# A change to a kernel

A Trainium2 kernel in Tile for eight cores. Each change is traced through the code before it is run; then its result is given, and at the end why.

## The inputs

From the reference program:

~~~python
kernel_name = 'mk_xattn_ffn_d1_seqx_r2_a7e938'
~~~

The reference program's inputs, by name, type and shape, before any split over the cores:

~~~text
x: bfloat16 [8, 1024, 512]
ctx_1024: bfloat16 [8, 64, 512]
L0_xattn_Wq: bfloat16 [512, 512]
L0_xattn_bq: bfloat16 [512]
L0_xattn_Wk: bfloat16 [512, 512]
L0_xattn_bk: bfloat16 [512]
L0_xattn_Wv: bfloat16 [512, 512]
L0_xattn_bv: bfloat16 [512]
L0_xattn_Wo: bfloat16 [512, 512]
L0_xattn_bo: bfloat16 [512]
L0_ffn_w_freq_real: bfloat16 [512, 512]
L0_ffn_w_freq_imag: bfloat16 [512, 512]
L0_ffn_bias: bfloat16 [512]
~~~

## The kernel

This version passes the check below.

~~~python
import ml_dtypes
import numpy as np
from concourse import bass, mybir
from concourse.libnrt import ArmIdentity, get_fabric
BF = mybir.dt.bfloat16
F32 = mybir.dt.float32
ET = mybir.EngineType
AF = mybir.ActivationFunctionType
OP = mybir.AluOpType
D = 512
ISQ = 1.0 / float(np.sqrt(32.0))
WS = ("Wq", "Wk", "Wv", "Wo")
PE_COL = 1.0 / 1950
R_LO, R_HI = 1e-30, 1e20
XN_ENG = {"DVE": 0.33}
def input_shard_spec():
    return {"L0_xattn_" + k: (("core_a", "core_b"), "hbm") for k in WS}
def rank0_of(arm):
    base = arm.logical - arm.logical % 8
    for k in range(128):
        a = ArmIdentity(k, n=128)
        if a.logical == base:
            return a.pa
def dft_tables():
    n = np.arange(D)
    ang = 2.0 * np.pi * (np.outer(n, n) % D) / D
    c, s = np.cos(ang), np.sin(ang)
    c1, s1 = c.copy(), s.copy()
    c1[0], s1[0] = 0.0, 0.0
    f1 = np.zeros((8, 128, 4, 192))
    for r in range(8):
        rows = np.array([t * 128 + 16 * r + i for t in range(4) for i in range(16)])
        blk = np.concatenate([c1[:, rows], s1[:, rows], -c1[:, rows]], axis=1)
        f1[r] = blk.reshape(4, 128, 192).transpose(1, 0, 2)
    f2 = np.concatenate([c[:, 0:257], s[:, 1:256]], axis=1).reshape(4, 128, D).transpose(1, 0, 2) / D
    return f1.astype(ml_dtypes.bfloat16), f2.astype(ml_dtypes.bfloat16)
class Op:
    def __init__(self, name, engs, fn, deps=(), prio=0.0, ready=0.0, alloc=None, uses=()):
        self.name, self.engs, self.fn, self.prio, self.ready = name, engs, fn, prio, ready
        self.deps, self.alloc, self.uses = list(deps), alloc, list(uses)
CHUNKS = [(0, 2), (2, 2), (4, 1), (5, 1), (6, 1), (7, 1)]
ORDER = """
    warm0 wWq wWk st0 wWqe:A wWv wWke:A st1 wWo rs00 warm1 wWve:D rs01 wWoe:D xn0 warm2 loads bW xn1 xT0 tWq st3 bq
    xT1 ctx xT1e:A xT0e:D tWk bqe ctxe0 st2 q01 ctxe1 rs1 q00 tWv qe01:D xn3 k xn2 qe00:A tWo xT3 ke0 xT2 ke1 v
    xT2e:D xT3e:A tW s02 ve1 s00 ex02 q11 ve0 ex00 s01 qe11:A s03 q10 ex03 ex01 s13 s12 qe10:A xb1 av1 A0 nm1 ex12
    s10 ex13 s11 A1 xb3 ex10 av0 ex11 st4 aT1 A2 xb5 aT1e:D A3 rs2 st5 wo1 Ae:A xn4 xb6 rs3 nm0 xT4 M xT4e:A xn5 xb2
    re1 xT5 av3 Me xT5e:A q20 rb1 xb7 x1T1 q31 nm3 aT0 q30 Mall qe31:D qe20:A aT3 x1T1e:D aT0e:A av2 qe30:D s20
    aT3e:A xc1 s32 nm2 s30 ex20 wo3 ex30 st7 ex32 aT2 q21 re3 aT2e:A xb0 f10 rs5 xc3 st6 qe21:A x1T3 xb4 rb3 wo2 xn7
    fi10 xT7 x1T3e:A re2 s22 xT7e:A av5 f30 xc2 rs4 nm5 rb2 q50 fi30 q51 ex22 xn6 aT5 qe50:D qe51:A x1T2 aT5e:D av4
    s50 x1T2e:A nm4 s52 ex50 wo5 ex52 aT4 re5 av7 aT4e:A f20 xc5 rb5 nm7 x1T5 wo4 fi20 x1T5e:A aT7 re4 f50 aT7e:A
    xc4 rb4 x1T4 fi50 wo7 x1T4e:D xT6 re7 f40 xT6e:A xc7 rb7 q40 fi40 q41 qe40:D x1T7 qe41:A wo0 x1T7e:D s40 re0 s42
    ex40 f70 xc0 ex42 x1T0 fi70 f7256 rb0 x1T0e:D av6 fi7256 f00 nm6 guard aT6 aT6e:A fi00 wo6 re6 xc6 x1T6 rb6
    x1T6e:D f6256 f60 fi6256 fi60
"""
def kernel(tc, ins, outs):
    nc = tc.nc
    out = outs[0]
    x = ins["x"]
    ctx = ins["ctx_1024"]
    fab = get_fabric()
    f1_np, f2_np = dft_tables()
    ident_d = nc.inline_tensor(np.eye(128).astype(ml_dtypes.bfloat16), name="ident_c")
    f1_d = nc.inline_tensor(f1_np.reshape(8, 128, 768), name="f1_c")
    f2_d = nc.inline_tensor(f2_np.reshape(128, 2048), name="f2_c")
    pid = nc.partition_id([ET.SP])
    with (
        tc.sbuf_pool(name="const", bufs=1) as cp,
        tc.sbuf_pool(name="work", bufs=4) as wp,
        tc.sbuf_pool(name="slow", bufs=1) as zp,
        tc.psum_pool(name="psm", bufs=6) as psm,
        tc.psum_pool(name="psa", bufs=1) as psa,
    ):
        ident = cp.tile([128, 128], BF, name="ident")
        wn = {k: cp.tile([128, 256], BF, name=f"n{k}") for k in WS}
        ws = {k: cp.tile([128, 2, 128], BF, name=f"s{k}") for k in WS}
        ctxn = cp.tile([64, D], BF, name="ctxn")
        xp = [cp.tile([128, 1, D], BF, name=f"x{j}") for j in range(2)]
        xp += [cp.tile([128, 2, D], BF, name=f"xp{c}") for c in range(1, 4)]
        xt = [xp[0][:, 0, :], xp[1][:, 0, :]] + [xp[2 + c][:, u, :] for c in range(3) for u in range(2)]
        wr = cp.tile([128, 4, D], BF, name="wr")
        wi = cp.tile([128, 4, D], BF, name="wi")
        f1 = cp.tile([128, 4, 192], BF, name="f1")
        f2 = cp.tile([128, 4, D], BF, name="f2")
        brow = {k: cp.tile([1, D], BF, name="b" + k) for k in ("bq",)}
        bbc = {k: cp.tile([128, D], BF, name="b" + k) for k in ("bv", "bo", "fb")}
        def wload(eng, k):
            eng.dma_start(out=wn[k][:], in_=ins["L0_xattn_" + k][:, :])
        def xload(eng, i):
            n = 1 if i < 2 else 2
            j = i if i < 2 else 2 * (i - 1)
            eng.dma_start(out=xp[i][:], in_=x[bass.ds(pid, 1), j * 128:(j + n) * 128, :].rearrange("a (c p) i -> p (a c) i", p=128))
        def row(nm):
            return ins[nm][:].rearrange("(a n) -> a n", a=1)
        nc.scalar.dma_start(out=ident[:], in_=ident_d[:, :])
        wload(nc.scalar, "Wq")
        wload(nc.scalar, "Wk")
        wload(nc.gpsimd, "Wv")
        wload(nc.gpsimd, "Wo")
        for k in ("bq",):
            nc.gpsimd.dma_start(out=brow[k][:], in_=row("L0_xattn_" + k))
        xload(nc.sync, 0)
        xload(nc.sync, 1)
        nc.sync.dma_start(out=ctxn[:], in_=ctx[bass.ds(pid, 1), :, :].rearrange("a k d -> k (a d)"))
        xload(nc.sync, 2)
        def late_loads(e):
            def load(out, in_):
                d = nc.sync.dma_start(out=out, in_=in_)
                for k in WS:
                    tc.add_manual_dep(d.ins, evac[k].ins.name,
                                      mybir.DependencyInfo(mybir.DependencyClass.Sync, mybir.DependencyReason.DATA),
                                      reason="the weights go first")
            def fl(t, name):
                load(t[:], ins[name][:, :].rearrange("(c p) i -> p c i", p=128))
            def xl(i):
                j = 2 * (i - 1)
                load(xp[i][:], x[bass.ds(pid, 1), j * 128:(j + 2) * 128, :].rearrange("a (c p) i -> p (a c) i", p=128))
            load(bbc["bv"][:], row("L0_xattn_bv").to_broadcast([128, D]))
            load(f1[:].rearrange("p a b -> p (a b)"), f1_d[bass.ds(pid, 1), :, :].rearrange("a p f -> p (a f)"))
            fl(wr, "L0_ffn_w_freq_real")
            fl(wi, "L0_ffn_w_freq_imag")
            load(bbc["bo"][:], row("L0_xattn_bo").to_broadcast([128, D]))
            load(f2[:].rearrange("p a b -> p (a b)"), f2_d[:, :])
            xl(3)
            load(bbc["fb"][:], row("L0_ffn_bias").to_broadcast([128, D]))
            xl(4)
        nc.scalar.preload_act_table_set("natural_log_exp_and_others")
        eps = cp.tile([128, 1], F32, name="eps")
        nc.gpsimd.memset(eps[:], 1e-5)
        ones = cp.tile([1, 128], BF, name="ones")
        nc.gpsimd.memset(ones[:], 1.0)
        junk = cp.tile([128, D], BF, name="junk")
        warm = cp.tile([128, D], BF, name="warm")
        nc.vector.memset(warm[:], 0.0)
        kbd = cp.tile([128, 4, 2, 128], BF, name="kbd")
        nc.vector.memset(kbd[:], 0.0)
        vbd = cp.tile([128, 8, 66], BF, name="vbd")
        nc.vector.memset(vbd[:], 0.0)
        nc.vector.memset(vbd[0:64, :, 32:33], 1.0)
        nc.vector.memset(vbd[64:128, :, 65:66], 1.0)
        Mall = cp.tile([128, 4, D], BF, name="Mall")
        mine = cp.tile([64, D], BF, name="mine")
        stage = [cp.tile([128, D], BF, name=f"st{j}") for j in range(8)]
        land = cp.tile([128, 7, 8, D], BF, name="land")
        xb = [cp.tile([128, D], BF, name=f"xb{j}") for j in range(8)]
        wT = {k: cp.tile([128, 4, 2, 2, 128], BF, name="t" + k) for k in WS}
        ctxT = cp.tile([128, 4, 2, 64], BF, name="ctxT")
        bqc = cp.tile([128, 4], F32, name="bqc")
        AT = cp.tile([128, 4, 128], BF, name="AT")
        ps, sb, evac = {}, {}, {}
        ops = []
        def new(pool, key, shape, dt):
            if pool == "psa":
                ps[key] = psa.tile(shape, dt, name="psa_t")
                return ps[key]
            n = int(np.prod(shape[1:]))
            ap = psm.tile([128, D], F32, name="psm_t")[:]
            if dt == BF:
                ap = ap.bitcast(BF)
            ap = ap[0:shape[0], 0:n]
            if len(shape) == 3:
                ap = ap.rearrange("p (a b) -> p a b", a=shape[1])
            ps[key] = ap
            return ap
        def add(name, engs, cost, fn, deps=(), prio=0.0, ready=0.0, alloc=None, uses=()):
            if isinstance(engs, str):
                engs = {engs: cost}
            if alloc:
                alloc = (alloc, name)
                uses = [name] + list(uses)
            ops.append(Op(name, engs, fn, deps, prio, ready, alloc, uses))
        def move(e, o, i):
            return nc.vector.tensor_copy(o, i) if e == "DVE" else nc.scalar.copy(o, i)
        EVB = {"DVE": 0.34, "ACT": 0.48}
        def transpose_op(name, rows, dst, deps, prio, ready=0.0, cols=128):
            def pe(e):
                t = new("psm", name, [128, 4, cols], BF)
                for i, r in enumerate(rows()):
                    nc.tensor.transpose(t[:, i, :], r, ident[0:cols, 0:cols])
            add(name, "PE", cols * 4 * PE_COL, pe, deps, prio, ready, alloc="psm")
            add(name + "e", EVB, 0, lambda e: move(e, dst(), ps[name][:]), [name], prio, uses=[name])
        def warm_pe(e, n=6):
            t = new("psm", "warm0", [128, D], F32) if n == 6 else ps["warm0"]
            for _ in range(n):
                nc.tensor.matmul(t, lhsT=warm[:, 0:128], rhs=warm[:], start=True, stop=True)
        add("warm0", "PE", 2.7, warm_pe, [], -20, 0.4, alloc="psm")
        add("warm1", "PE", 1.0, lambda e: warm_pe(e, 4), ["wWo"], -20, uses=["warm0"])
        add("warm2", "PE", 0.45, lambda e: warm_pe(e, 2), ["wWo"], -20, uses=["warm0"])
        for w, k in enumerate(WS):
            def w_pe(e, k=k):
                t = new("psm", "w" + k, [128, 2, 128], BF)
                for i in range(2):
                    nc.tensor.transpose(t[:, i, :], wn[k][:, i * 128:(i + 1) * 128], ident[:])
            add("w" + k, "PE", 0.22, w_pe, [], ready=(3.1, 3.3, 3.8, 4.4)[w], alloc="psm")
            add("w" + k + "e", {"DVE": .22, "ACT": .33}, 0,
                lambda e, k=k: evac.__setitem__(k, move(e, ws[k][:], ps["w" + k])), ["w" + k], uses=["w" + k])
        def w_bcast(e):
            with tc.collective(replica_groups=[list(range(8))], shared_outs=[wT[k][:] for k in WS], sems=4) as cc:
                incs = [cc.remote_dma_broadcast_einops(wT[k][:].rearrange("p a b t o -> p (a b) (t o)"),
                                                       ws[k][:].rearrange("p t o -> p (t o)"), remote_sem=cc.sems[n],
                                                       repeat="R p f -> S p R f") for n, k in enumerate(WS)]
                for n, k in enumerate(WS):
                    cc.wait_inc(cc.sems[n], incs[n], acquire=[wT[k][:]])
        add("bW", "POOL", 0.2, w_bcast, ["w" + k + "e" for k in WS])
        for n, k in enumerate(WS):
            add("t" + k, "DMA", 1.45 if n else 1.2, lambda e: None, ["t" + WS[n - 1] if n else "bW"])
        add("loads", "SP", 0.0, late_loads, ["w" + k + "e" for k in WS])
        add("tW", "POOL", 0.1, lambda e: None, ["tWo"])
        def ctx_pe(e):
            t = new("psm", "ctx", [128, 4, 64], BF)
            for i in range(4):
                nc.tensor.transpose(t[:, i, :], ctxn[:, i * 128:(i + 1) * 128], ident[0:64, 0:64])
        add("ctx", "PE", 0.22, ctx_pe, [], -8.4, 4.8, alloc="psm")
        add("ctxe0", {"ACT": .28}, 0, lambda e: move(e, ctxT[:, :, 0, :], ps["ctx"][:]), ["ctx"], -9, uses=["ctx"])
        add("ctxe1", {"ACT": .28}, 0, lambda e: move(e, ctxT[:, :, 1, :], ps["ctx"][:]), ["ctx"], -9, uses=["ctx"])
        def bq_pe(e):
            t = new("psm", "bq", [128, 4], F32)
            for i in range(4):
                nc.tensor.matmul(t[:, i:i + 1], lhsT=brow["bq"][:, i * 128:(i + 1) * 128], rhs=ones[:, 0:1],
                                 start=True, stop=True)
        add("bq", "PE", 0.18, bq_pe, [], -8.4, 4.8, alloc="psm")
        add("bqe", "DVE", 0.1, lambda e: nc.vector.tensor_copy(bqc[:], ps["bq"][:]), ["bq"], -9, uses=["bq"])
        def k_pe(e):
            t = new("psm", "k", [128, 4, 64], F32)
            for o in range(4):
                for i in range(4):
                    nc.tensor.matmul(t[:, o, :], lhsT=wT["Wk"][:, o, i // 2, i % 2, :], rhs=ctxT[:, i, 0, :],
                                     start=(i == 0), stop=(i == 3))
        def k_evac(hs):
            def fn(e):
                for h in hs:
                    dst = kbd[32 * h:32 * h + 32, :, h // 2, (h % 2) * 64:(h % 2) * 64 + 64]
                    src = ps["k"][32 * h:32 * h + 32, :, :]
                    if e == "ACT":
                        nc.scalar.mul(dst, src, ISQ)
                    else:
                        nc.vector.tensor_scalar(dst, src, ISQ, None, OP.mult)
            return fn
        add("k", "PE", 0.6, k_pe, ["ctxe0"] + ["tWk"], -7, alloc="psm")
        add("ke0", "DVE", 0.7, k_evac((0, 2)), ["k"], -7, uses=["k"])
        add("ke1", "ACT", 0.75, k_evac((1, 3)), ["k"], -7, uses=["k"])
        def v_pe(e):
            t = new("psm", "v", [128, D], F32)
            for i in range(4):
                nc.tensor.matmul(t[:], lhsT=ctxT[:, i, :, :].rearrange("p a k -> p (a k)"), rhs=wT["Wv"][:, :, i // 2, i % 2, :],
                                 start=(i == 0), stop=(i == 3))
        def v_evac(h):
            def half(t, p):
                return t[p].rearrange("p (u a d) -> p u a d", u=8, a=2)[:, :, h, :]
            p = slice(64 * h, 64 * h + 64)
            nc.vector.tensor_tensor(vbd[p, :, 33 * h:33 * h + 32], half(ps["v"], p), half(bbc["bv"], p), OP.add)
        add("v", "PE", 2048 * PE_COL, v_pe, ["ctxe0", "ctxe1"] + ["tWv"], 5, alloc="psm")
        for h in range(2):
            add(f"ve{h}", "DVE", 0.35, lambda e, h=h: v_evac(h), ["v"], 5, 11.5, uses=["v"])
        def spec1(k):
            def fn(e):
                if k == 0:
                    new("psm", "A0", [128, 4, 128], F32)
                for d in range(4):
                    nc.tensor.matmul(ps["A0"][:, k, :], lhsT=wr[:, d, k * 128:(k + 1) * 128], rhs=f1[:, d, 0:128],
                                     start=(d == 0), stop=False)
                for d in range(4):
                    nc.tensor.matmul(ps["A0"][:, k, :], lhsT=wi[:, d, k * 128:(k + 1) * 128], rhs=f1[:, d, 64:192],
                                     start=False, stop=(d == 3))
            return fn
        for k in range(4):
            add(f"A{k}", "PE", 1024 * PE_COL, spec1(k), [f"A{k - 1}"] if k else [], 6 + .1 * k, 15.1,
                alloc=None if k else "psm", uses=[] if not k else ["A0"])
        add("Ae", {"DVE": .6, "ACT": .48}, 0, lambda e: move(e, AT[:], ps["A0"][:]), ["A3"], 6, uses=["A0"])
        def spec2(e):
            t = new("psm", "M", [64, D], F32)
            for a, (lo, hi) in enumerate(((0, 257), (257, 512))):
                for k in range(4):
                    nc.tensor.matmul(t[:, lo:hi], lhsT=AT[:, k, a * 64:(a + 1) * 64], rhs=f2[:, k, lo:hi],
                                     start=(k == 0), stop=(k == 3))
        qs = cp.tile([64, 256], F32, name="qs")
        def spec_e(e):
            p = ps["M"]
            nc.vector.tensor_copy(qs[:, 0:255], p[:, 257:512])
            nc.vector.tensor_copy(mine[:, 0:257:256], p[:, 0:257:256])
            nc.vector.tensor_tensor(mine[:, 1:256], p[:, 1:256], qs[:, 0:255], OP.add)
            nc.vector.tensor_tensor(mine[:, 511:256:-1], p[:, 1:256], qs[:, 0:255], OP.subtract)
        def bcast(e):
            with tc.collective(replica_groups=[list(range(8))], shared_outs=[Mall[:]], sems=1) as cc:
                inc = cc.remote_dma_broadcast_einops(Mall[:], mine[:], remote_sem=cc.sems[0],
                                                     repeat="R (t i) c -> S (R i) t c",
                                                     sizes={"t": 4, "i": 16})
                cc.wait_inc(cc.sems[0], inc, acquire=[Mall[:]])
        add("M", "PE", 2048 * PE_COL, spec2, ["Ae"], 6, 16.9, alloc="psm")
        add("Me", "DVE", 1.12, spec_e, ["M"], 6, uses=["M"])
        add("Mall", "POOL", 3.2, bcast, ["Me"], 6)
        XREADY = (3.5, 4.3, 5.5, 5.5, 17.6, 17.6, 19.0, 19.0)
        T = 4.7
        CH = list(CHUNKS)
        chunk_of = {j0 + u: (c, u) for c, (j0, n) in enumerate(CH) for u in range(n)}
        def st1(e, c, u, j):
            st = wp.tile([128, 6], F32, name="st")
            nc.vector.bn_stats(st[:], xt[j])
            nc.vector.bn_aggr(sb["mv", c][:, u, :], st[:])
        def rs1(e, c, lo, hi):
            rs = sb["rs", c][:, lo:hi, :]
            nc.scalar.activation(rs, sb["mv", c][:, lo:hi, 1:2], AF.Ln, bias=eps[:])
            nc.scalar.activation(rs, rs, AF.Exp, scale=-0.5)
        def xn(e, c, u, j):
            sb["xn", j] = wp.tile([128, D], BF, name="xn")
            eng = nc.vector if e == "DVE" else nc.gpsimd
            eng.tensor_scalar(sb["xn", j][:], xt[j], sb["mv", c][:, u, 0:1], sb["rs", c][:, u, :],
                              OP.subtract, OP.mult)
        def xb_f(e, j):
            nc.gpsimd.tensor_tensor(xb[j][:], xt[j], bbc["bo"][:], OP.add)
        def q_pe(e, c, n, h):
            t = new("psm", f"q{c}{h}", [128, 2, n], F32)
            for a in range(2):
                o = 2 * h + a
                for i in range(4):
                    nc.tensor.matmul(t[:, a, :], lhsT=wT["Wq"][:, o, i // 2, i % 2, :],
                                     rhs=sb["xT", c][:, i, :], start=(i == 0), stop=(i == 3))
        def q_ev(e, c, n, h):
            t, d = ps[f"q{c}{h}"], sb["qT", c][:, 2 * h:2 * h + 2, :]
            if e == "DVE":
                nc.vector.tensor_tensor(d, t, bqc[:, 2 * h:2 * h + 2].unsqueeze(2).to_broadcast([128, 2, n]), OP.add)
            else:
                for a in range(2):
                    nc.scalar.activation(d[:, a, :], t[:, a, :], AF.Identity, bias=bqc[:, 2 * h + a:2 * h + a + 1])
        def s_pe(e, c, n, o, w):
            t = new("psm", f"s{c}{o}", [128, 2 * w, n], F32)
            for a in range(2 * w):
                nc.tensor.matmul(t[:, a, :], lhsT=kbd[:, o + a // 2, a % 2, :], rhs=sb["qT", c][:, o + a // 2, :],
                                 start=True, stop=True)
        def s_ex(e, c, o, w):
            nc.scalar.activation(sb["ex", c][:, 2 * o:2 * o + 2 * w, :], ps[f"s{c}{o}"], AF.Exp)
        for c, (j0, nt) in enumerate(CH):
            b, n = j0 * T, nt * 128
            bl, bq_ = (-7, -7.6) if c == 0 else (b, b)
            sb["mv", c] = cp.tile([128, nt, 2], F32, name=f"mv{c}")
            sb["rs", c] = cp.tile([128, nt, 1], F32, name=f"rs{c}")
            sb["xT", c] = cp.tile([128, 4, n], BF, name=f"xT{c}")
            sb["qT", c] = cp.tile([128, 4, n], BF, name=f"qT{c}")
            sb["ex", c] = cp.tile([128, 8, n], BF, name=f"ex{c}")
            for u in range(nt):
                j = j0 + u
                add(f"st{j}", "DVE", 0.8, lambda e, c=c, u=u, j=j: st1(e, c, u, j), ["xn1"] if j > 1 else [], bl - 3, XREADY[j])
                add(f"xn{j}", XN_ENG, 0, lambda e, c=c, u=u, j=j: xn(e, c, u, j), [f"rs{c}" + (str(u) if c == 0 else "")], bl - 2.5)
                add(f"xb{j}", "POOL", 1.35, lambda e, j=j: xb_f(e, j), [], b + 8, max(XREADY[j], 15.6))
                transpose_op(f"xT{j}",
                             lambda j=j: [sb["xn", j][:, i * 128:(i + 1) * 128] for i in range(4)],
                             lambda c=c, u=u: sb["xT", c][:, :, u * 128:u * 128 + 128], [f"xn{j}"], bl - 1.5)
            if c == 0:
                for u in range(2):
                    add(f"rs{c}{u}", "ACT", 0.43, lambda e, c=c, u=u: rs1(e, c, u, u + 1), [f"st{u}"])
            else:
                add(f"rs{c}", "ACT", 0.43, lambda e, c=c, nt=nt: rs1(e, c, 0, nt), [f"st{j0 + u}" for u in range(nt)])
            for h in range(2):
                add(f"q{c}{h}", "PE", 8 * n * PE_COL, lambda e, c=c, n=n, h=h: q_pe(e, c, n, h),
                    [f"xT{j0 + u}e" for u in range(nt)] + ["tWq"], bq_ + h, alloc="psm")
                add(f"qe{c}{h}", {"DVE": .06 + .27 * nt, "ACT": .4 + .16 * nt}, 0,
                    lambda e, c=c, n=n, h=h: q_ev(e, c, n, h), [f"q{c}{h}", "bqe"], bq_ + h, uses=[f"q{c}{h}"])
            w = 2 // nt
            for o in range(0, 4, w):
                add(f"s{c}{o}", "PE", 2 * w * n * PE_COL, lambda e, c=c, n=n, o=o, w=w: s_pe(e, c, n, o, w),
                    [f"qe{c}{o // 2}", "ke0", "ke1"], b + 1 + o * .5, alloc="psm")
                add(f"ex{c}{o}", "ACT", 0.48, lambda e, c=c, o=o, w=w: s_ex(e, c, o, w),
                    [f"s{c}{o}"], b + 1 + o * .5, uses=[f"s{c}{o}"])
        def av(e, j):
            t = new("psa", f"av{j}", [128, 2, 512], F32)
            c, o = chunk_of[j][0], chunk_of[j][1] * 128
            for u in range(8):
                nc.tensor.matmul(t[:, u // 4, (u % 4) * 66:(u % 4) * 66 + 66], lhsT=sb["ex", c][:, u, o:o + 128],
                                 rhs=vbd[:, u, :], start=True, stop=True)
        rcs = cp.tile([128, 8, 2, 8], F32, name="rcs")
        okl = cp.tile([128, 128], F32, name="okl")
        okh = cp.tile([128, 128], F32, name="okh")
        nok = cp.tile([128, 1], F32, name="nok")
        bad = cp.tile([128, 1], F32, name="bad")
        landb = cp.tile([128, 7], F32, name="landb")
        badb = cp.tile([128, 8], BF, name="badb")
        nc.gpsimd.memset(landb[:], 0.0)
        def norm(e, j):
            pv = ps[f"av{j}"][:, :, 0:264].rearrange("p a (h e) -> p a h e", e=33)
            rc = rcs[:, j, :, :].unsqueeze(3)
            nc.vector.reciprocal(rc, pv[:, :, :, 32:33])
            at = sb["at", j] = wp.tile([128, D], BF, name="at")
            nc.vector.tensor_tensor(at[:].rearrange("p (a h e) -> p a h e", a=2, h=8), pv[:, :, :, 0:32],
                                    rc.to_broadcast([128, 2, 8, 32]), OP.mult)
        def wo(e, j):
            t = new("psm", f"wo{j}", [128, D], F32)
            for i in range(4):
                nc.tensor.matmul(t[:], lhsT=sb["aT", j][:, i, :], rhs=wT["Wo"][:, :, i // 2, i % 2, :], start=(i == 0), stop=(i == 3))
        def resid(e, j):
            sb["x1", j] = wp.tile([128, D], BF, name="x1")
            sm = sb["sm", j] = wp.tile([128, 1], F32, name="sm")
            nc.vector.scalar_tensor_tensor(sb["x1", j][:], ps[f"wo{j}"][:], 1.0, xb[j][:], OP.mult, OP.add, accum_out=sm[:])
        def x1b(e, j):
            sb["x1b", j] = wp.tile([128, D], BF, name="x1b")
            nc.vector.tensor_tensor(sb["x1b", j][:], sb["x1", j][:], bbc["fb"][:], OP.add)
        def rs2(e, j):
            rs = sb["rs2", j] = wp.tile([128, 1], F32, name="rs2")
            em = wp.tile([128, 1], F32, name="em")
            sq = wp.tile([128, 1], F32, name="sq")
            nc.scalar.activation(em[:], sb["sm", j][:], AF.Square, scale=1.0 / D)
            nc.scalar.activation(em[:], em[:], AF.Identity, scale=-1.0, bias=eps[:])
            nc.scalar.activation(junk[:], sb["x1", j][:], AF.Square, accum_out=sq[:])
            nc.scalar.activation(rs[:], sq[:], AF.Ln, scale=1.0 / D, bias=em[:])
            nc.scalar.activation(rs[:], rs[:], AF.Exp, scale=-0.5)
        def tr_dst(nm, j):
            sb[nm, j] = wp.tile([128, 4, 128], BF, name=nm)
            return sb[nm, j][:]
        def parts(j):
            return [(0, 512)] if j < 6 else [(0, 256), (256, 512)]
        def ffn(e, j, lo, hi):
            t = new("psm", f"f{j}{lo}", [128, D], F32)
            for i in range(4):
                nc.tensor.matmul(t[:, lo:hi], lhsT=sb["x1T", j][:, i, :], rhs=Mall[:, i, lo:hi], start=(i == 0), stop=(i == 3))
        def final(e, j, lo, hi):
            nc.vector.scalar_tensor_tensor(stage[j][:, lo:hi], ps[f"f{j}{lo}"][:, lo:hi], sb["rs2", j][:],
                                           sb["x1b", j][:, lo:hi], OP.mult, OP.add)
        for j in range(8):
            b, c = j * T + 4, chunk_of[j][0]
            add(f"av{j}", "PE", 528 * PE_COL, lambda e, j=j: av(e, j), ["ve0", "ve1"] + [f"ex{c}{o}" for o in range(0, 4, 2 // CH[c][1])],
                b, alloc="psa")
            add(f"nm{j}", "DVE", 0.89, lambda e, j=j: norm(e, j), [f"av{j}"], b, uses=[f"av{j}"])
            transpose_op(f"aT{j}", lambda j=j: [sb["at", j][:, i * 128:(i + 1) * 128] for i in range(4)],
                         lambda j=j: tr_dst("aT", j), [f"nm{j}"], b + 1)
            add(f"wo{j}", "PE", 2048 * PE_COL, lambda e, j=j: wo(e, j), [f"aT{j}e"] + ["tWo"],
                b + 2, alloc="psm")
            add(f"re{j}", "DVE", 0.62, lambda e, j=j: resid(e, j), [f"wo{j}", f"xb{j}"], b + 2, uses=[f"wo{j}"])
            add(f"rb{j}", "ACT", 1.25, lambda e, j=j: rs2(e, j), [f"re{j}"], b + 3)
            add(f"xc{j}", "DVE", 0.34, lambda e, j=j: x1b(e, j), [f"re{j}"], b + 3.5)
            transpose_op(f"x1T{j}", lambda j=j: [sb["x1", j][:, i * 128:(i + 1) * 128] for i in range(4)],
                         lambda j=j: tr_dst("x1T", j), [f"re{j}"], b + 3)
            for lo, hi in parts(j):
                add(f"f{j}{lo}", "PE", 4 * (hi - lo) * PE_COL, lambda e, j=j, lo=lo, hi=hi: ffn(e, j, lo, hi),
                    [f"x1T{j}e", "Mall"], b + 4, alloc="psm")
                add(f"fi{j}{lo}", "DVE", 0.1 + 0.56 * (hi - lo) / 512, lambda e, j=j, lo=lo, hi=hi: final(e, j, lo, hi),
                    [f"f{j}{lo}", f"rb{j}", f"xc{j}"], b + 4, uses=[f"f{j}{lo}"])
        def guard(e):
            rv = rcs[:].rearrange("p j a h -> p (j a h)")
            nc.vector.tensor_scalar(okl[:], rv, R_LO, None, OP.is_ge)
            nc.vector.scalar_tensor_tensor(okh[:], rv, R_HI, okl[:], OP.is_le, OP.mult)
            nc.vector.tensor_reduce(nok[:], okh[:], mybir.AxisListType.X, OP.add)
            nc.vector.tensor_scalar(bad[:], nok[:], -1.0, 128.0, OP.mult, OP.add)
            nc.vector.tensor_copy(badb[:, 7:8], bad[:])
        add("guard", "DVE", 1.2, guard, [f"nm{j}" for j in range(8)], 7 * T + 7.2)
        steps = {o.name: o for o in ops}
        done = set()
        with tc.manual_schedule(engines={ET.PE, ET.DVE, ET.Activation, ET.Pool}):
            for tok in ORDER.split():
                n, _, e = tok.partition(":")
                o = steps[n]
                assert done.issuperset(o.deps), n
                o.fn({"D": "DVE", "A": "ACT", "": next(iter(o.engs))}[e])
                done.add(n)
        assert len(done) == len(ops)
        last = [n for n in ORDER.split() if n[:2] == "fi" or n == "guard"]
        pieces = [(int(n[2]), int(n[3:]), hi) for n in last if n != "guard" for lo, hi in parts(int(n[2])) if lo == int(n[3:])]
        flag_at = min(last.index("guard") + 1, len(pieces))
        with tc.collective(replica_groups=[list(range(8))], shared_outs=[land[:], landb[:]], sems=len(pieces) + 1) as cc:
            sems = cc.sems
            for arm in tc.SwitchCoreId(engines=[ET.Pool], n=128):
                r = arm.logical % 8
                d = rank0_of(arm)
                if r != 0:
                    m = fab.get_dma_mask(arm.pa.rid, int(arm.pa.se_id), d.rid, int(d.se_id))
                    for n, (j, lo, hi) in enumerate(pieces + [(None, 0, 0)]):
                        if n == flag_at:
                            cc.remote_dma(landb[:, r - 1:r], bad[:], remote_sem=sems[-1],
                                          pid=d.pnc, routing_id=d.rid, dma_engine_mask=m)
                        if j is None:
                            break
                        cc.remote_dma(land[:, r - 1, j, lo:hi], stage[j][:, lo:hi], remote_sem=sems[n],
                                      pid=d.pnc, routing_id=d.rid, dma_engine_mask=m)
                else:
                    cc.wait_entry_barrier(synchronizes=[land[:], landb[:]])
                    for n, (j, lo, hi) in enumerate(pieces + [(None, 0, 0)]):
                        if n == flag_at:
                            cc.wait_inc(sems[-1], 80, acquire=[landb[:]])
                        if j is None:
                            break
                        cc.wait_inc(sems[n], 80, acquire=[land[:, :, j, lo:hi]])
        for arm in tc.SwitchCoreId(engines=[ET.SP], n=128):
            if arm.logical % 8 == 0:
                for j, lo, hi in pieces:
                    nc.sync.dma_start(out=out[0, j * 128:(j + 1) * 128, lo:hi], in_=stage[j][:, lo:hi])
                    nc.sync.dma_start(out=out[1:8, j * 128:(j + 1) * 128, lo:hi].rearrange("b p d -> p b d"),
                                      in_=land[:, :, j, lo:hi])
        onec = cp.tile([128, 1], BF, name="onec")
        nc.gpsimd.memset(onec[:], 1.0)
        nc.vector.tensor_copy(badb[:, 0:7], landb[:])
        pf = psm.tile([128, D], F32, name="psm_t")
        nc.tensor.matmul(pf[0:1, 0:8], lhsT=onec[:], rhs=badb[:], start=True, stop=True)
        cnt = cp.tile([1, 1], F32, name="cnt")
        flag = cp.tile([1, 1], mybir.dt.int32, name="flag")
        nc.vector.tensor_reduce(cnt[:], pf[0:1, 0:8], mybir.AxisListType.X, OP.add)
        nc.vector.tensor_scalar(flag[:], cnt[:], 0.0, None, OP.is_gt)
        unsafe = nc.values_load(flag[0:1, 0:1], engines=[ET.SP, ET.PE, ET.DVE, ET.Activation, ET.Pool], min_val=0, max_val=1)
        with tc.If(unsafe > 0):
            with tc.For_i(0, 8, 1) as bi:
                nc.sync.dma_start(out=ctxn[:], in_=ctx[bass.ds(bi, 1), :, :].rearrange("a k d -> k (a d)"))
                ctx_pe("")
                for a in range(2):
                    nc.vector.tensor_copy(ctxT[:, :, a, :], ps["ctx"])
                k_pe("")
                k_evac((0, 1, 2, 3))("DVE")
                v_pe("")
                v_evac(0)
                v_evac(1)
                with tc.For_i(0, 1024, 128) as ti:
                    xz = xp[0][:, 0, :]
                    nc.sync.dma_start(out=xz, in_=x[bass.ds(bi, 1), bass.ds(ti, 128), :].rearrange("a p i -> p (a i)"))
                    xt[0] = xz
                    CH[0] = (0, 1)
                    for k in ("xT", "qT", "ex"):
                        sb[k, 0] = sb[k, 5]
                    st1("DVE", 0, 0, 0)
                    st1("DVE", 0, 1, 0)
                    rs1("ACT", 0, 0, 2)
                    xn("DVE", 0, 0, 0)
                    xb_f("POOL", 0)
                    def flip(dst, src):
                        t = new("psm", "flip", [128, 4, 128], BF)
                        for i in range(4):
                            nc.tensor.transpose(t[:, i, :], src[:, i * 128:(i + 1) * 128], ident[:])
                        nc.vector.tensor_copy(dst, t)
                    flip(sb["xT", 0][:], sb["xn", 0][:])
                    for h in range(2):
                        q_pe("", 0, 128, h)
                        q_ev("ACT", 0, 128, h)
                    sc = psa.tile([128, 2, 512], F32, name="psa_t")
                    for o in range(4):
                        nc.tensor.matmul(sc[:, o // 2, (o % 2) * 256:(o % 2) * 256 + 256], lhsT=sb["qT", 0][:, o, :],
                                         rhs=kbd[:, o, :, :].rearrange("p a k -> p (a k)"), start=True, stop=True)
                    mx = zp.tile([128, 16], F32, name="mx")
                    sh = wr[:].rearrange("p a b -> p (a b)").bitcast(F32).rearrange("p (h k) -> p h k", k=64)
                    pz = wi[:].rearrange("p a b -> p (a b)")[:, 0:1024]
                    sv = sc[:].rearrange("p a (h k) -> p (a h) k", k=64)
                    nc.vector.tensor_reduce(mx[:], sv, mybir.AxisListType.X, OP.max)
                    nc.vector.tensor_tensor(sh, sv, mx[:].unsqueeze(2).to_broadcast([128, 16, 64]), OP.subtract)
                    nc.scalar.activation(pz, sh.rearrange("p h k -> p (h k)"), AF.Exp)
                    for g in range(2):
                        flip(sb["ex", 0][:, 4 * g:4 * g + 4, :], pz[:, g * 512:(g + 1) * 512])
                    av("", 0)
                    norm("", 0)
                    sb["aT", 0] = wp.tile([128, 4, 128], BF, name="aT")
                    flip(sb["aT", 0][:], sb["at", 0][:])
                    wo("", 0)
                    resid("", 0)
                    rs2("", 0)
                    x1b("", 0)
                    sb["x1T", 0] = wp.tile([128, 4, 128], BF, name="x1T")
                    flip(sb["x1T", 0][:], sb["x1", 0][:])
                    ffn("", 0, 0, 512)
                    oz = stage[0] = xp[1][:, 0, :]
                    final("", 0, 0, 512)
                    nc.sync.dma_start(out=out[bass.ds(bi, 1), bass.ds(ti, 128), :].rearrange("a p i -> p (a i)"), in_=oz)
~~~

## The check

Each version is built for the chip and then run in the instruction-level simulator with its race detector on. The run must end, and the outputs must be finite and agree with the reference within bounds. A version can fail by a data race, a semaphore race, a deadlock, NaN or inf, wrong values, a read of memory that it has not written, or a refusal by the build. The simulator fills memory that was never written with NaN and refuses most reads of bytes that still belong to an earlier tile. Tile gives a tile its slot at its first write; tiles of one tag take their slots in the order in which the code first writes them, while other ready work may be reordered; a deadlock over slots is found when the kernel is built.

## Change 1, to the kernel above

~~~diff
--- before.py
+++ after.py
@@ -38,19 +38,19 @@
     def __init__(self, name, engs, fn, deps=(), prio=0.0, ready=0.0, alloc=None, uses=()):
         self.name, self.engs, self.fn, self.prio, self.ready = name, engs, fn, prio, ready
         self.deps, self.alloc, self.uses = list(deps), alloc, list(uses)
-CHUNKS = [(0, 2), (2, 2), (4, 1), (5, 1), (6, 1), (7, 1)]
+CHUNKS = [(0, 1), (1, 1), (2, 2), (4, 1), (5, 1), (6, 1), (7, 1)]
 ORDER = """
-    warm0 wWq wWk st0 wWqe:A wWv wWke:A st1 wWo rs00 warm1 wWve:D rs01 wWoe:D xn0 warm2 loads bW xn1 xT0 tWq st3 bq
-    xT1 ctx xT1e:A xT0e:D tWk bqe ctxe0 st2 q01 ctxe1 rs1 q00 tWv qe01:D xn3 k xn2 qe00:A tWo xT3 ke0 xT2 ke1 v
-    xT2e:D xT3e:A tW s02 ve1 s00 ex02 q11 ve0 ex00 s01 qe11:A s03 q10 ex03 ex01 s13 s12 qe10:A xb1 av1 A0 nm1 ex12
-    s10 ex13 s11 A1 xb3 ex10 av0 ex11 st4 aT1 A2 xb5 aT1e:D A3 rs2 st5 wo1 Ae:A xn4 xb6 rs3 nm0 xT4 M xT4e:A xn5 xb2
-    re1 xT5 av3 Me xT5e:A q20 rb1 xb7 x1T1 q31 nm3 aT0 q30 Mall qe31:D qe20:A aT3 x1T1e:D aT0e:A av2 qe30:D s20
-    aT3e:A xc1 s32 nm2 s30 ex20 wo3 ex30 st7 ex32 aT2 q21 re3 aT2e:A xb0 f10 rs5 xc3 st6 qe21:A x1T3 xb4 rb3 wo2 xn7
-    fi10 xT7 x1T3e:A re2 s22 xT7e:A av5 f30 xc2 rs4 nm5 rb2 q50 fi30 q51 ex22 xn6 aT5 qe50:D qe51:A x1T2 aT5e:D av4
-    s50 x1T2e:A nm4 s52 ex50 wo5 ex52 aT4 re5 av7 aT4e:A f20 xc5 rb5 nm7 x1T5 wo4 fi20 x1T5e:A aT7 re4 f50 aT7e:A
-    xc4 rb4 x1T4 fi50 wo7 x1T4e:D xT6 re7 f40 xT6e:A xc7 rb7 q40 fi40 q41 qe40:D x1T7 qe41:A wo0 x1T7e:D s40 re0 s42
-    ex40 f70 xc0 ex42 x1T0 fi70 f7256 rb0 x1T0e:D av6 fi7256 f00 nm6 guard aT6 aT6e:A fi00 wo6 re6 xc6 x1T6 rb6
-    x1T6e:D f6256 f60 fi6256 fi60
+    warm0 wWq st0 wWk wWke:A wWqe:A wWv wWve:D rs0 wWo wWoe:A bW tWq warm1 st1 rs1 xn0 xT0 xT0e:A ctx ctxe0 xn1 st2
+    bq xT1 q01 bqe ctxe1 xb0 q00 st3 xT1e:A rs2 q11 tWk k q10 xb5 qe01:A xn3 xT3 xn2 xT2 ke0 qe10:D tWv xT2e:D
+    qe00:A xb1 v ve1 qe11:A ke1 xT3e:A s02 ex02 s00 ex00 tWo s10 q21 xb7 ve0 av0 nm0 s12 q20 qe20:D aT0 A0 ex12 ex10
+    av1 tW qe21:A aT0e:A s23 ex23 s21 ex21 s20 s22 nm1 ex22 ex20 st4 rs3 A1 A2 A3 Ae:A st5 av2 wo0 xn4 aT1 M nm2 re0
+    rs4 xT4 aT1e:A aT2 xn5 Me xT4e:A aT2e:A st7 rs6 st6 xT5 xT5e:A wo1 re1 x1T0 x1T0e:A q31 wo2 q30 xc0 qe31:D rb1
+    xb2 rb0 re2 xn7 qe30:A x1T1 x1T1e:D s32 ex32 q41 av3 nm3 Mall loads q40 rs5 f00 qe41:D s30 ex30 aT3 s42 ex42
+    qe40:D s40 x1T2 av4 xb3 rb2 fi00 f10 aT3e:D xc1 ex40 xc2 nm4 wo3 x1T2e:D aT4 fi10 aT4e:A re3 xb4 av5 f20 xn6
+    x1T3 x1T3e:A xT6 xT6e:A rb3 wo4 fi20 xT7 xT7e:A f30 nm5 aT5 aT5e:A xc3 q51 q50 qe51:A re4 wo5 rb4 s52 fi30 ex52
+    xc4 qe50:D s50 ex50 q60 x1T4 x1T4e:A re5 x1T5 xc5 x1T5e:D qe60:A rb5 q61 qe61:D av6 nm6 f40 fi40 s62 ex62 s60
+    aT6 f50 fi50 xb6 ex60 av7 nm7 aT6e:A wo6 re6 aT7+5 aT7e:D xc6 x1T6 x1T6e:D wo7 rb6 f60 re7 f6256 x1T7 fi60
+    fi6256 x1T7e:D f70+9 xc7 f7256 rb7 fi70 fi7256 guard
 """
 def kernel(tc, ins, outs):
     nc = tc.nc
@@ -146,7 +146,7 @@
         ctxT = cp.tile([128, 4, 2, 64], BF, name="ctxT")
         bqc = cp.tile([128, 4], F32, name="bqc")
         AT = cp.tile([128, 4, 128], BF, name="AT")
-        ps, sb, evac = {}, {}, {}
+        ps, sb, evac, pad = {}, {}, {}, {}
         ops = []
         def new(pool, key, shape, dt):
             if pool == "psa":
@@ -154,6 +154,8 @@
                 return ps[key]
             n = int(np.prod(shape[1:]))
             ap = psm.tile([128, D], F32, name="psm_t")[:]
+            for _ in range(pad.get(key, 0)):
+                nc.tensor.matmul(ap[:, 0:128], lhsT=warm[:, 0:128], rhs=warm[:, 0:128], start=True, stop=True)
             if dt == BF:
                 ap = ap.bitcast(BF)
             ap = ap[0:shape[0], 0:n]
@@ -176,21 +178,20 @@
                 t = new("psm", name, [128, 4, cols], BF)
                 for i, r in enumerate(rows()):
                     nc.tensor.transpose(t[:, i, :], r, ident[0:cols, 0:cols])
-            add(name, "PE", cols * 4 * PE_COL, pe, deps, prio, ready, alloc="psm")
+            add(name, "PE", cols * 4 * PE_COL, pe, list(deps) + (["warm1"] if name == "xT0" else []), prio, ready, alloc="psm")
             add(name + "e", EVB, 0, lambda e: move(e, dst(), ps[name][:]), [name], prio, uses=[name])
         def warm_pe(e, n=6):
             t = new("psm", "warm0", [128, D], F32) if n == 6 else ps["warm0"]
             for _ in range(n):
                 nc.tensor.matmul(t, lhsT=warm[:, 0:128], rhs=warm[:], start=True, stop=True)
         add("warm0", "PE", 2.7, warm_pe, [], -20, 0.4, alloc="psm")
-        add("warm1", "PE", 1.0, lambda e: warm_pe(e, 4), ["wWo"], -20, uses=["warm0"])
-        add("warm2", "PE", 0.45, lambda e: warm_pe(e, 2), ["wWo"], -20, uses=["warm0"])
+        add("warm1", "PE", 1.0, lambda e: warm_pe(e, 4), ["wWo", "warm0"], -20, uses=["warm0"])
         for w, k in enumerate(WS):
             def w_pe(e, k=k):
                 t = new("psm", "w" + k, [128, 2, 128], BF)
                 for i in range(2):
                     nc.tensor.transpose(t[:, i, :], wn[k][:, i * 128:(i + 1) * 128], ident[:])
-            add("w" + k, "PE", 0.22, w_pe, [], ready=(3.1, 3.3, 3.8, 4.4)[w], alloc="psm")
+            add("w" + k, "PE", 0.22, w_pe, ["warm0"], ready=(3.1, 3.3, 3.8, 4.4)[w], alloc="psm")
             add("w" + k + "e", {"DVE": .22, "ACT": .33}, 0,
                 lambda e, k=k: evac.__setitem__(k, move(e, ws[k][:], ps["w" + k])), ["w" + k], uses=["w" + k])
         def w_bcast(e):
@@ -339,16 +340,12 @@
             for u in range(nt):
                 j = j0 + u
                 add(f"st{j}", "DVE", 0.8, lambda e, c=c, u=u, j=j: st1(e, c, u, j), ["xn1"] if j > 1 else [], bl - 3, XREADY[j])
-                add(f"xn{j}", XN_ENG, 0, lambda e, c=c, u=u, j=j: xn(e, c, u, j), [f"rs{c}" + (str(u) if c == 0 else "")], bl - 2.5)
+                add(f"xn{j}", XN_ENG, 0, lambda e, c=c, u=u, j=j: xn(e, c, u, j), [f"rs{c}"], bl - 2.5)
                 add(f"xb{j}", "POOL", 1.35, lambda e, j=j: xb_f(e, j), [], b + 8, max(XREADY[j], 15.6))
                 transpose_op(f"xT{j}",
                              lambda j=j: [sb["xn", j][:, i * 128:(i + 1) * 128] for i in range(4)],
                              lambda c=c, u=u: sb["xT", c][:, :, u * 128:u * 128 + 128], [f"xn{j}"], bl - 1.5)
-            if c == 0:
-                for u in range(2):
-                    add(f"rs{c}{u}", "ACT", 0.43, lambda e, c=c, u=u: rs1(e, c, u, u + 1), [f"st{u}"])
-            else:
-                add(f"rs{c}", "ACT", 0.43, lambda e, c=c, nt=nt: rs1(e, c, 0, nt), [f"st{j0 + u}" for u in range(nt)])
+            add(f"rs{c}", "ACT", 0.43, lambda e, c=c, nt=nt: rs1(e, c, 0, nt), [f"st{j0 + u}" for u in range(nt)])
             for h in range(2):
                 add(f"q{c}{h}", "PE", 8 * n * PE_COL, lambda e, c=c, n=n, h=h: q_pe(e, c, n, h),
                     [f"xT{j0 + u}e" for u in range(nt)] + ["tWq"], bq_ + h, alloc="psm")
@@ -444,13 +441,15 @@
         done = set()
         with tc.manual_schedule(engines={ET.PE, ET.DVE, ET.Activation, ET.Pool}):
             for tok in ORDER.split():
-                n, _, e = tok.partition(":")
+                n, _, k = tok.partition("+")
+                n, _, e = n.partition(":")
+                pad[n] = int(k or 0)
                 o = steps[n]
                 assert done.issuperset(o.deps), n
                 o.fn({"D": "DVE", "A": "ACT", "": next(iter(o.engs))}[e])
                 done.add(n)
         assert len(done) == len(ops)
-        last = [n for n in ORDER.split() if n[:2] == "fi" or n == "guard"]
+        last = [n.partition("+")[0] for n in ORDER.split() if n[:2] == "fi" or n == "guard"]
         pieces = [(int(n[2]), int(n[3:]), hi) for n in last if n != "guard" for lo, hi in parts(int(n[2])) if lo == int(n[3:])]
         flag_at = min(last.index("guard") + 1, len(pieces))
         with tc.collective(replica_groups=[list(range(8))], shared_outs=[land[:], landb[:]], sems=len(pieces) + 1) as cc:
@@ -509,10 +508,10 @@
                     xt[0] = xz
                     CH[0] = (0, 1)
                     for k in ("xT", "qT", "ex"):
-                        sb[k, 0] = sb[k, 5]
+                        sb[k, 0] = sb[k, 6]
                     st1("DVE", 0, 0, 0)
-                    st1("DVE", 0, 1, 0)
-                    rs1("ACT", 0, 0, 2)
+                    st1("DVE", 0, 0, 0)
+                    rs1("ACT", 0, 0, 1)
                     xn("DVE", 0, 0, 0)
                     xb_f("POOL", 0)
                     def flip(dst, src):
~~~

### Trace

1. Hunks in order.
- `CHUNKS`: seven chunks; chunk 0 and 1 have one tile each, chunk 2 has tiles 2 and 3, chunks 3 to 6 hold tiles 4 to 7. The shapes of `mv`, `rs`, `xT`, `qT` and `ex` follow.
- `ORDER`: a new trace order. It moves `loads`, renames `rs`, `q`, `s` and `ex` tokens, and adds `aT7+5` and `f70+9`. It touches tags `psm_t` (6 slots), `psa_t` (1 slot), the `wp` tags (4 slots), `bbc`, `xp`, `wr`, `wi`, `f1` and `f2`.
- `pad` dictionary, and filler matmuls into `ap[:, 0:128]` in `new`.
- `xT0` depends on `warm1`; `warm2` is removed; the `w` ops depend on `warm0`.
- `rs{c}` becomes uniform, `rs1(e, c, 0, nt)`.
- Token parsing with `+`; `last` strips the suffix.
- Fallback branch: `sb[k, 6]`, `st1` twice with u=0, and `rs1("ACT", 0, 0, 1)`.

2. Do the build-time asserts hold? `assert done.issuperset(o.deps)` is run along the order.
- `bW` follows all four `w..e` tokens. `tWq`, `tWk`, `tWv`, `tWo` and `tW` come in sequence.
- `warm1` follows `wWo`, and `xT0` follows `warm1` and `xn0`.
- `st2` and `st3` follow `xn1`; `rs2` follows both. `xn3` and `xn2` follow `rs2`.
- `q01` follows `xT0e` and `tWq`; `q11` follows `xT1e`; `q21` follows `xT2e` and `xT3e`.
- `s02` follows `qe01`, `ke0` and `ke1`. `av0` follows `ve0`, `ve1`, `ex00` and `ex02`.
- Chunk 2 has w=1, and `s20` to `s23` with their `ex` tokens all precede `av2`.
- `rs3` follows `st4`, `rs4` follows `st5`, `rs6` follows `st7` and `rs5` follows `st6`. Tile 7 is chunk 6 and `xn7` follows `rs6`; `xn6` follows `rs5`.
- `f00` follows `Mall` and `x1T0e`. `re3` follows `xb3`, `re4` follows `xb4`, `re6` follows `xb6`, and `re2` follows `xb2`.
- `q60` follows `xT7e`, and `av7` follows `ex60` and `ex62`. `guard` is last.

No op lists `loads` among its dependencies, so the assert accepts it at any point after the `w..e` tokens. In this sample no assert trips.

3. Where `loads` now stands. In the passing order it is token 16, `warm2 loads bW`, ahead of every consumer. In the new order it appears in the fifth line: `av3 nm3 Mall loads q40`. `late_loads` holds the only writes of these tiles:
- `load(bbc["bv"][:], ...)`, `load(bbc["bo"][:], ...)` and `load(bbc["fb"][:], ...)`
- `f1`, `f2`, `wr` and `wi`
- `xl(3)` into `xp[3]` (tiles 4 and 5) and `xl(4)` into `xp[4]` (tiles 6 and 7)

The prologue loads only `xload(nc.sync, 0)`, `1` and `2`, plus `ctxn`, `ident`, the weights and `brow`.

4. Readers traced before `loads`, in order of the tokens.
- `xb0` (line 2): `nc.gpsimd.tensor_tensor(xb[j][:], xt[j], bbc["bo"][:], OP.add)` reads `bbc["bo"]`.
- `xb5` (line 2) reads `xt[5]`, which is `xp[3][:, 1, :]`, and also `bbc["bo"]`.
- `ve1` and `ve0` read `half(bbc["bv"], p)`.
- `xb7` reads `xp[4]`.
- `A0` to `A3` read `wr`, `wi` and `f1`; `M` reads `f2`.
- `st4`, `st5`, `st7` and `st6` run `bn_stats(st[:], xt[j])` on `xp[3]` and `xp[4]`.
- `xc0` reads `bbc["fb"]`.

Does any other line write these tiles earlier? The memsets cover `eps`, `ones`, `warm`, `kbd`, `vbd`, `landb` and `onec` only. The writes to `wr` and `wi` in the fallback come after everything. So none of these tiles has a writer traced before its first reader.

5. Can the DMA be hoisted, since SP is absent from `manual_schedule(engines={ET.PE, ET.DVE, ET.Activation, ET.Pool})`? SP work may be reordered when it is ready. Dependencies, however, come from the order of tracing. At `xb0` the tile `bbc["bo"]` has no earlier write, so the read carries no read-after-write edge. When `loads` is traced later, its DMA into `bbc["bo"]` is a write after the reads `xb0`, `xb5`, `xb1`, `xb7` and `xb2`, and it must follow them. The manual edges in `load` add only waits on `evac[k]`. The `ready=max(XREADY[j], 15.6)` values are stored in `Op` and never used by the loop. Every schedule therefore runs `xb0` against bytes that no instruction has written.

6. One complication: a tile gets its slot at its first write, and here the first access is a read. Two consequences are possible. If the reader has to wait for a slot that only the DMA triggers, while the DMA waits for the reader, there is a cycle and the build would stop on it. The builder could also refuse a read before any write outright. Neither behaviour shows in the printed lines, and the Trainium skill does not say. The printed lines do fix the data flow: `bbc["bo"]` is read before it is written. If that read is let through, NaN fill goes into `xb`, `vbd`, `AT` and `Mall`, and so into every output.

7. The filler matmuls. `pad[n]` is set before `o.fn`, and the keys `aT7` and `f70` match `new("psm", name, ...)` and `f"f{j}{lo}"` with j=7, lo=0.
- `lhsT=warm[:, 0:128]` and `rhs=warm[:, 0:128]` are bf16 in SBUF and were written by `nc.vector.memset(warm[:], 0.0)`. The output is fp32, 128 columns within one bank.
- For `aT7`, five matmuls write bytes 0 to 511; four bf16 transposes then cover bytes 0 to 1023. The Trainium skill, "PSUM — Partial Sum Buffer", states that 2-byte transposes overwrite and never accumulate, and that matmuls complete in program order.
- For `f70`, the group into `t[:, 0:256]` opens with `start=(i == 0)`, which overwrites the filler. `final` reads columns 0:256 only.

The filler is harmless to the values.

8. Slots of `psm_t` at the start. `warm0`, `wWq`, `wWk`, `wWv` and `wWo` take five slots. Each `w` tile is freed by its evacuation and `warm0` by `warm1`. `xT0`, `ctx`, `bq`, `xT1`, `q01` and `q00` follow; `xT0` is freed by `xT0e` before `ctx` is allocated, so at most five are live. At `q11`, `k` and `q10` the live tiles are `q01`, `q00`, `q11`, `k` and `q10`. `qe01` frees one, `xT3` and `xT2` bring the count to six, and `qe10` frees one before `v`. The count stays within six. For `psa_t`, each `av` is followed by its `nm` before the next `av`: 0, 1, 2, 3, 4, 5, 6, 7.

9. The collective. `last` holds ten `fi` tokens with `guard` at index 10, so `flag_at = min(11, 10) = 10`. That is the sentinel entry, where the flag transfer is issued before `break`. The semaphore count stays at 11 and each wait stays at 80.

10. Fallback. `sb["mv", 0]` is now `[128, 1, 2]`, and u=0 with `rs1(.., 0, 1)` stays inside it. `sb[k, 6]` has n=128, which fits `q_pe("", 0, 128, h)`. The repeated `st1` rewrites the same values.

11. Weighing. The fault certain on every schedule is the late `loads` token. `xb0` on GpSimd reads `bbc["bo"]` with no prior writer, and reads of `xp[3]`, `bbc["bv"]`, `wr`, `wi`, `f1` and `f2` follow. NaN in the outputs is downstream of that read. A build-time stop over a tile read before it has a slot is possible but rests on builder behaviour that is not printed. The forecast is a read of never-written memory.

Verdict before the run: it reads memory that it has not written, or goes out of bounds (chance of passing: 3 in 100).

### Result

The version read memory that it had not written, or went out of bounds.

~~~text
concourse.bass_interp.WorkerFailure: Worker process crashed during simulation: 1 (exit code 1), 2 (exit code 1), 3 (exit code 1), 4 (exit code 1), 5 (exit code 1), 6 (exit code 1), 8 (exit code 1)
Worker 1 raised RuntimeError: Attempt to read data for sbuf tensor bbo_133 (id: 27) accessed memory that's uninitialized
(The other workers' errors are in this exception's `raised`, and on stderr.)
~~~

## Trying a fix

Steps 3 to 5 found this: `bbo_133` is `bbc["bo"]`, read by `xb0` before `loads` traces its only write; worker 1 carries that message. The other late-loaded tiles share the slip. Returning `loads` to its place before `bW`, after all four evacuations, supplies every write first.

~~~diff
--- before.py
+++ after.py
@@ -41,10 +41,10 @@
 CHUNKS = [(0, 1), (1, 1), (2, 2), (4, 1), (5, 1), (6, 1), (7, 1)]
 ORDER = """
-    warm0 wWq st0 wWk wWke:A wWqe:A wWv wWve:D rs0 wWo wWoe:A bW tWq warm1 st1 rs1 xn0 xT0 xT0e:A ctx ctxe0 xn1 st2
+    warm0 wWq st0 wWk wWke:A wWqe:A wWv wWve:D rs0 wWo wWoe:A loads bW tWq warm1 st1 rs1 xn0 xT0 xT0e:A ctx ctxe0 xn1 st2
     bq xT1 q01 bqe ctxe1 xb0 q00 st3 xT1e:A rs2 q11 tWk k q10 xb5 qe01:A xn3 xT3 xn2 xT2 ke0 qe10:D tWv xT2e:D
     qe00:A xb1 v ve1 qe11:A ke1 xT3e:A s02 ex02 s00 ex00 tWo s10 q21 xb7 ve0 av0 nm0 s12 q20 qe20:D aT0 A0 ex12 ex10
     av1 tW qe21:A aT0e:A s23 ex23 s21 ex21 s20 s22 nm1 ex22 ex20 st4 rs3 A1 A2 A3 Ae:A st5 av2 wo0 xn4 aT1 M nm2 re0
     rs4 xT4 aT1e:A aT2 xn5 Me xT4e:A aT2e:A st7 rs6 st6 xT5 xT5e:A wo1 re1 x1T0 x1T0e:A q31 wo2 q30 xc0 qe31:D rb1
-    xb2 rb0 re2 xn7 qe30:A x1T1 x1T1e:D s32 ex32 q41 av3 nm3 Mall loads q40 rs5 f00 qe41:D s30 ex30 aT3 s42 ex42
+    xb2 rb0 re2 xn7 qe30:A x1T1 x1T1e:D s32 ex32 q41 av3 nm3 Mall q40 rs5 f00 qe41:D s30 ex30 aT3 s42 ex42
     qe40:D s40 x1T2 av4 xb3 rb2 fi00 f10 aT3e:D xc1 ex40 xc2 nm4 wo3 x1T2e:D aT4 fi10 aT4e:A re3 xb4 av5 f20 xn6
     x1T3 x1T3e:A xT6 xT6e:A rb3 wo4 fi20 xT7 xT7e:A f30 nm5 aT5 aT5e:A xc3 q51 q50 qe51:A re4 wo5 rb4 s52 fi30 ex52
~~~

Every reader of `bbc`, `f1`, `f2`, `wr`, `wi`, `xp[3]` and `xp[4]` now follows its load and waits for it. Of the compute instructions the loads wait only for the weight evacuations, so `xb0`, `xb5` and `xb7` holding Pool closes no cycle. Live `psm_t` tiles peak at six, `psa_t` at one. The remaining risk is a second fault in the new order or in the filler matmuls, which the early crash would have hidden; a pass is likely. Chance of passing: 88 in 100.

The patched version passed the check.

The run confirms that `loads` before `bW` cures the fault, and that slots, ordering and values in the new order pass; it was not run on a chip. Filler and fallback hunks were not tested alone. Only the late place of `loads` is given up. The order still rests on token position: naming `loads` in the `deps` of `xb`, `ve`, `st4` to `st7`, `A0`, `M` and `xc` would let the assert guard it.

## Why change 1 failed

By the check and the code, accesses are tied together in the order in which `ORDER` traces them; a read traced before any write of its tile has no write to wait for, and `ready` is never used. Before the change, `loads` at token 17, ahead of every consumer, gave each of these reads a write to wait for.

A chip would be harmed too (not run): GpSimd would add stale SBUF bytes in place of the bias, and `wr`, `wi`, `f1`, `f2`, `xp[3]` and `xp[4]` would be read unloaded.

The trace in hindsight. Steps 3 to 5 decided it.

Step 3 is false in "the only writes of these tiles": `wr` and `wi` are also written in the fallback through `sh` and `pz`, as step 4 itself notes. Two positions are also miscounted there: `loads` is token 17 of the passing order, not 16, and it stands in the sixth line of the new order, not the fifth. Step 4 is false in calling its list "in order of the tokens": `xb7` is traced before `ve0`, and `st4` before `A1`; the readers it names do all stand before `loads`. Other counts hold on recount: six live `psm_t` tiles at `xT2`, ten `fi` tokens, `flag_at` 10, 11 semaphores.

Step 6 rested on builder behaviour that is not printed. The first result settles it: the build neither refused the early read nor found a slot cycle, and the simulator stopped at the read of unwritten bytes. The patched version passed with the slots and the flag position as steps 8 and 9 counted them.

To carry over. When a change rewrites a hand-written trace order, find each token that writes a tile, loads included, and confirm that it precedes every reader of what it writes. An assert on declared dependencies misses a producer that no op lists.
